# A change to a kernel

A Trainium2 kernel in raw Bass. Each change is traced through the code before it is run; then its result is given, and at the end why.

## The inputs

The reference program's inputs, by name, type and shape:

~~~text
r_bottom_output: float32 [2048, 128]
ids: int32 [2048, 26]
tbl_0: float32 [1000, 128]
tbl_1: float32 [1250, 128]
tbl_2: float32 [1250, 128]
tbl_3: float32 [1250, 128]
tbl_4: float32 [1250, 128]
tbl_5: float32 [1000, 128]
tbl_6: float32 [1250, 128]
tbl_7: float32 [1000, 128]
tbl_8: float32 [1250, 128]
tbl_9: float32 [125000, 128]
tbl_10: float32 [12500, 128]
tbl_11: float32 [1000, 128]
tbl_12: float32 [1250, 128]
tbl_13: float32 [1000, 128]
tbl_14: float32 [1000, 128]
tbl_15: float32 [1000, 128]
tbl_16: float32 [12500, 128]
tbl_17: float32 [1250, 128]
tbl_18: float32 [1000, 128]
tbl_19: float32 [12500, 128]
tbl_20: float32 [1250, 128]
tbl_21: float32 [12500, 128]
tbl_22: float32 [1250, 128]
tbl_23: float32 [1000, 128]
tbl_24: float32 [12500, 128]
tbl_25: float32 [1000, 128]
W_top1: float32 [479, 512]
b_top1: float32 [512]
W_top2: float32 [512, 256]
b_top2: float32 [256]
W_top3: float32 [256, 1]
~~~

## The kernel

This version passes the check below.

~~~python
from contextlib import ExitStack
import numpy as np
import concourse.bass as bass
from concourse import mybir
F32 = mybir.dt.float32
F32R = mybir.dt.float32r
I32 = mybir.dt.int32
ALU = mybir.AluOpType
ACT = mybir.ActivationFunctionType
P = 128
BATCH = 2048
D = 128
NTAB = 26
NF = NTAB + 1
TILES = BATCH // P
TB = 2
BLOCKS = TILES // TB
NB = TB * P
S = 4
Q = P // S
QB = TB * Q
UQ = 16
UNITS = Q // UQ
IN_LAST = (2, 6)
IN_PICK, IN_DENSE = (2, 10), (2, 7)
NB2 = 2 * NB
FP = 32
K = (NF - 1) // 2
FC = 9
PC = FC * K
NC = NF // FC
GW = NF + K
H1, H2 = 512, 256
V = 1000
VP = 125
VC = V // VP
SPLIT = 2
RAW_PARTS = slice(0, 112), slice(112, VP)
SIDE = 5
PICKED = [18, 0, 5, 7, 11, 13, 14, 15, 23, 25]
X = len(PICKED)
assert X == 2 * SIDE
TABLE_AT = [f for f in range(NTAB) if f not in PICKED] + PICKED
X0 = NF - X
R = X0
ORDER = [0] + [f + 1 for f in TABLE_AT]
def cut(start, sizes, end):
    out = []
    for n in sizes:
        out.append(range(start, start + n))
        start += n
    assert start == end
    return out
ROWS = [cut(0, [4, 4, 4, 4, 1], X0), cut(0, [4, 4, 4, 3, 2], X0)]
OWN = cut(0, [2] * SIDE, X)
NEXT = cut(SIDE, [2, 2, 1], X)
PRE = len(OWN) + len(NEXT) - SIDE
HOT = 2
STEPS = [("rows", 0, 0), ("staged", 0), ("staged", 1), ("pick", 0), ("rows", 0, 1),
         ("pick", 1), ("rows", 0, 2), ("pick", 2), ("rows", 0, 3), ("pick", 3), ("rows", 0, 4), ("pick", 4),
         ("dense", 0), ("rows", 1, 0), ("dense", 1), ("rows", 1, 1),
         ("rows", 1, 2), ("dense", 2), ("rows", 1, 3), ("rows", 1, 4), ("dense", 3)]
FIRST_STEPS = [("rows", 0, 0), ("own", 0), ("own", 1), ("rows", 0, 1), ("own", 2), ("rows", 0, 2), ("own", 3),
               ("rows", 0, 3), ("own", 4), ("rows", 0, 4), ("next", 0), ("next", 1),
               ("rows", 1, 0), ("next", 2), ("rows", 1, 1), ("rows", 1, 2), ("rows", 1, 3), ("rows", 1, 4)]
HIGH_AT = {None: (0, 1), ("rows", 0, 0): (2, 3), ("own", 0): (4, 5), ("own", 1): (6,), ("rows", 0, 1): (7,),
           ("own", 2): (8, 9)}
RAWS = 3
LAST_STEPS = STEPS[:STEPS.index(("rows", 1, 0)) + 1] + [
    ("rows", 1, 1), ("rows", 1, 2), ("dense", 1), ("bottom", 0), ("rows", 1, 3), ("rows", 1, 4), ("dense", 2),
    ("dense", 3), ("dense", 0, 0)]
GROUP_KINDS = "pick", "rows", "own", "next"
GROUP_AT = {step: n for n, step in enumerate(s for s in STEPS if s[0] in GROUP_KINDS)}
GROUP_FIRST = {step: n for n, step in enumerate(s for s in FIRST_STEPS if s[0] in GROUP_KINDS)}
GROUPS = len(GROUP_AT)
RING = 3
assert GROUPS % RING == 0 and PRE % RING == 0 and len(GROUP_FIRST) == GROUPS + PRE
assert list(GROUP_AT) == [s for s in LAST_STEPS if s[0] in GROUP_KINDS]
LAST_ROWS = [("rows", t, len(ROWS[t]) - 1) for t in range(TB)]
assert all(GROUP_FIRST[s] <= PRE + GROUP_AT[s] for s in LAST_ROWS)
def group(b, step):
    if b == 0:
        return GROUP_FIRST[step]
    return PRE + GROUPS * b + GROUP_AT[step]
def slot(b, step):
    return (GROUP_FIRST if b == 0 else GROUP_AT)[step] % RING
def feat_end(b, t):
    if b == 0 and t == 0:
        return max(group(0, LAST_ROWS[0]), group(0, ("own", len(OWN) - 1))) + 1
    return group(b, LAST_ROWS[t] if t else ("pick", SIDE - 1)) + 1
def last_pick(b, back=0):
    return group(b, ("pick", SIDE - 1 - back) if b else ("next", len(NEXT) - 1 - back))
MLP = 7
STORES = 2 * 16
SIGNALS = {("pick", 0): (0, 4, 9, 13), ("pairs", 1, 0): (16,), ("pairs", 1, 1): (34,), ("pick", 1): (0, 6, 11),
           ("rows", 0, 2): (2,), ("pick", 2): (4, 9, 14), ("pick", 3): (2, 7, 13), ("pick", 4): (1, 6, 12),
           ("dense", 0): (1,), ("rows", 1, 0): (0,), ("dense", 1): (2, 4, 7), ("pairs", 0, 0): (26,),
           ("pairs", 0, 1): (30, 62), ("rows", 1, 1): (0,), ("dense", 2): (1, 4, 6), ("dense", 3): (0,)}
FIRST_SIGNALS = {**{(kind, p): tuple(n for a in range(len(tables_of[p])) for n in (16 * a + 3, 16 * a + 11))
                    for kind, tables_of in (("own", OWN), ("next", NEXT)) for p in range(len(tables_of))},
                 **{("rows", 1, k): (0,) for k in range(len(ROWS[1]))}}
SIGNALS_BLOCK = sum(len(at) for at in SIGNALS.values())
SIGNALS_FIRST = sum(len(FIRST_SIGNALS.get(step, ())) for step in FIRST_STEPS)
FREE = 7
LATE = TB * (X0 - 1) + X0 - 1 - FREE - SIGNALS_FIRST
assert SIGNALS_BLOCK == TB * (X0 - 1) and set(STEPS[:STEPS.index(("pick", SIDE - 2)) + 1]) <= set(LAST_STEPS)
def signals_ahead(b, t, j):
    if b == 0:
        return (X0 - 1) * t + j - FREE
    late = 0 if b == BLOCKS - 1 and t else LATE
    return SIGNALS_FIRST + SIGNALS_BLOCK * (b - 1) + (j if t else j - (X0 - 1)) + late
RUNS = BLOCKS + 1
LAST_LOADS = [{"sp": [(0, 0), (0, 1), (1, 0), (1, 1), (2, 0), (2, 1)],
               "pool": [(0, 2), (0, 3), (1, 2), (1, 3), (2, 2), (2, 3)]},
              {"sp": [(0, 0), (0, 1), (1, 0), (2, 0)], "pool": [(0, 3), (1, 3), (1, 2), (2, 3)],
               "act": [(0, 2), (1, 1), (2, 1), (2, 2)]}]
for loads_of in LAST_LOADS:
    assert sorted(sum(loads_of.values(), [])) == [(c, s) for c in range(NC) for s in range(S)]
def pair_rows():
    rows = []
    for f in range(NF):
        for k in range(1, K + 1):
            a, b = sorted((ORDER[f], ORDER[(f + k) % NF]))
            rows.append(a * NF - a * (a + 1) // 2 + b - a - 1)
    return rows
def wait(eng, sem, value):
    if value <= 0:
        return
    eng.wait_ge(sem, value)
def tower(nc, bottom, idx_rows, idx_cols, idx_own, idx_next, tables, w1p, w1b, b1, w2, b2, w3, consts, out):
    with ExitStack() as ctx:
        def sb(name, shape, dt=F32):
            return ctx.enter_context(nc.sbuf_tensor(name, shape, dt))
        def sem(name):
            return ctx.enter_context(nc.semaphore(name))
        const = sb("const", [P, P + VC])
        ident = const[:, 0:P]
        w1p_sb = sb("w1p_sb", [PC, NC, H1])
        w1b_sb = sb("w1b_sb", [P, H1])
        w2_sb = sb("w2_sb", [P, H1 // P, H2])
        w3_sb = sb("w3_sb", [P, H2 // P])
        b1_sb = sb("b1_sb", [P, H1 // P])
        b2_sb = sb("b2_sb", [P, H2 // P])
        parts = sb("parts", [VP, X, SPLIT, VC, D], F32R)
        work = sb("work", [P, 2 * VC * D])
        third = sb("third", [VP, VC, D])
        raw = [work[0:VP, n * VC * D:(n + 1) * VC * D].rearrange("p (c d) -> p c d", c=VC) for n in range(RAWS - 1)]
        raw.append(third[:, :, :])
        idx = [sb(f"idx{t}", [P, R - 1], I32) for t in range(TB)]
        rows = [sb(f"rows{t}", [P, R, D]) for t in range(TB)]
        feat = [sb(f"feat{t}", [P, Q, S, NF]) for t in range(TB)]
        ids32 = sb("ids32", [P, (SIDE - 1) * NB2], I32)
        staged = sb("staged", [P, SIDE, TB, P])
        ids_last = sb("ids_last", [P, 2 * NB], I32)
        ids_next = staged[:, :, :, :].rearrange("p f t n -> p (f t n)").bitcast(I32)
        onehot = [sb(f"onehot{h}", [VP, VC, NB2], F32R) for h in range(HOT)]
        gram = sb("gram", [P, NF, QB])
        gram_last = gram[:, :, :].rearrange("p g q -> p (g q)").rearrange("p (t g q) -> p t g q", t=TB, g=NF)
        pairs = sb("pairs", [PC, NC, S, QB])
        pairs_last = [rows[t][0:PC, 0:NC, :].rearrange("p c (s q) -> p c s q", s=S) for t in range(TB)]
        h1 = work[:, 0:H1 // P * NB].rearrange("p (c n) -> p c n", n=NB)
        h2 = work[:, H1 // P * NB:(H1 + H2) // P * NB].rearrange("p (c n) -> p c n", n=NB)
        rest = (H1 + H2) // P * NB
        botT = work[:, rest:rest + NB].rearrange("p (s t q) -> p s t q", s=S, t=TB)
        y = work[0:1, rest + NB:rest + 2 * NB]
        scratch = nc.dram_tensor("scratch", (BLOCKS - 1, P, GW, QB), F32, kind="Internal").ap()
        scratch_last = nc.dram_tensor("scratch_last", (TB, P, GW, Q), F32, kind="Internal").ap()
        turn_ps = ctx.enter_context(nc.psum_tensor("turn_ps", [P, RING, 4, P], F32))
        gram_ps = ctx.enter_context(nc.psum_tensor("gram_ps", [P, 2, 512], F32))
        rows_at = ctx.enter_context(nc.psum_tensor("rows_at", [P, VC], F32))
        mlp_ps = ctx.enter_context(nc.psum_tensor("mlp_ps", [P, 2, 2, NB], F32))
        const_in = sem("const_in")
        weights_in = sem("weights_in")
        raw_in = [sem(f"raw_in{n}") for n in range(RAWS)]
        part_hi = sem("part_hi")
        part_lo = sem("part_lo")
        pad_zero = sem("pad_zero")
        rows_at_in = sem("rows_at_in")
        idx_in = [sem(f"idx_in{t}") for t in range(TB)]
        bottom_in = [sem(f"bottom_in{t}") for t in range(TB)]
        own_in = [sem(f"own_in{n}") for n in range(len(OWN))]
        next_in = sem("next_in")
        ids_in = [sem(f"ids_in{h}") for h in range(2)]
        gathered = [[sem(f"gathered{t}_{k}") for k in range(len(ROWS[t]))] for t in range(TB)]
        step_done = sem("step_done")
        group_done = sem("group_done")
        group_out = sem("group_out")
        staged_out = sem("staged_out")
        onehot_done = sem("onehot_done")
        unit_done = sem("unit_done")
        unit_out = sem("unit_out")
        gram_stored = sem("gram_stored")
        pairs_in = [sem(f"pairs_in{c}") for c in range(NC)]
        last_pairs_by = [{by: [sem(f"last_pairs{t}_{by}{c}") for c in range(NC)] for by in LAST_LOADS[t]}
                         for t in range(TB)]
        bot_done = sem("bot_done")
        mlp_done = sem("mlp_done")
        mlp_out = sem("mlp_out")
        y_stored = sem("y_stored")
        block = ctx.enter_context(nc.Block())
        def pair_rows_of(scratch_of, c, s):
            flat = scratch_of[s * FP:(s + 1) * FP, :, :].rearrange("f g q -> (f g) q")
            at = FC * c * (GW + 1) + 1
            return flat[at:at + FC * (GW + 1), :].rearrange("(f g) n -> f g n", g=GW + 1)[:, 0:K, :]
        def hot(odd, g):
            return onehot[(PRE + SIDE * odd + g) % HOT]
        def load_last_pairs(eng, by, t):
            eng.wait_ge(gram_stored, STORES * (BLOCKS + t))
            for c, s in LAST_LOADS[t][by]:
                eng.dma_start(pairs_last[t][:, c, s, :], pair_rows_of(scratch_last[t], c, s))\
                   .then_inc(last_pairs_by[t][by][c], 16)
        def own_ids(p):
            return ids_last[:, :] if p == len(OWN) - 1 else ids32[:, p * 2 * NB:(p + 1) * 2 * NB]
        @block.sync
        def _(sp):
            def load_ids(b):
                sp.wait_ge(onehot_done, len(OWN) - 1 if b == 1 else PRE + SIDE * b)
                cols = slice(0, (SIDE - 1) * NB2)
                sp.dma_start(ids32[:, cols], idx_cols[b][:, cols].to_broadcast((P, (SIDE - 1) * NB2)))                  .then_inc(ids_in[0], 16)
            def load_late_ids(b):
                sp.wait_ge(onehot_done, PRE + SIDE * b + 1)
                sp.dma_start(ids32[:, 0:NB2], idx_cols[b][:, (SIDE - 1) * NB2:].to_broadcast((P, NB2)))                  .then_inc(ids_in[1], 16)
            def load_tile(b, t):
                T = TB * b + t
                if b:
                    wait(sp, group_done, group(b - 1, LAST_ROWS[t]) + 1)
                sp.dma_start(idx[t][:, :], idx_rows[T]).then_inc(idx_in[t], 16)
                sp.dma_start(rows[t][:, 0, :], bottom[T]).then_inc(bottom_in[t], 16)
            def store_gram(tiles, gram_of, scratch_of):
                sp.wait_ge(unit_out, UNITS * tiles)
                sp.dma_start(scratch_of[:, 0:NF, :], gram_of).then_inc(gram_stored, 16)
                sp.dma_start(scratch_of[:, NF:GW, :], gram_of[:, 0:K, :]).then_inc(gram_stored, 16)
            def load_pairs(stores, pairs_of, scratch_of, bottoms, loaded):
                sp.wait_ge(gram_stored, STORES * stores)
                wait(sp, bot_done, bottoms)
                for c in range(NC):
                    for s in range(S):
                        sp.dma_start(pairs_of(c, s), pair_rows_of(scratch_of, c, s)).then_inc(loaded[c], 16)
            def store_block(b):
                store_gram(TB * (b + 1), gram[:, :, :], scratch[b])
            def load_block(b):
                load_pairs(b + 1, lambda c, s: pairs[:, c, s, :], scratch[b], b + 1, pairs_in)
            def load_raw(n):
                wait(sp, part_lo, n - RAWS + 1)
                rows_of = tables[PICKED[n]].rearrange("(p c) d -> p c d", p=VP)
                for part in RAW_PARTS:
                    sp.dma_start(raw[n % RAWS][part, :, :], rows_of[part, :, :]).then_inc(raw_in[n % RAWS], 16)
            def load_own(p):
                cols = slice(OWN[p].start * NB, OWN[p].stop * NB)
                sp.dma_start(own_ids(p), idx_own[:, cols].to_broadcast((P, 2 * NB))).then_inc(own_in[p], 16)
            load_tile(0, 0)
            sp.dma_start(const[:, :], consts).then_inc(const_in, 16)
            load_own(0)
            load_raw(0)
            load_raw(1)
            load_own(1)
            load_raw(2)
            load_tile(0, 1)
            load_raw(3)
            load_own(2)
            load_raw(4)
            load_own(3)
            load_raw(5)
            load_own(4)
            load_raw(6)
            sp.dma_start(ids_next[:, :], idx_next.to_broadcast((P, SIDE * NB))).then_inc(next_in, 16)
            for n in range(7, X):
                load_raw(n)
            load_ids(1)
            for dst, src in ((w1p_sb, w1p), (w1b_sb, w1b), (w2_sb, w2), (w3_sb, w3), (b1_sb, b1), (b2_sb, b2)):
                sp.dma_start(dst[:], src).then_inc(weights_in, 16)
            load_tile(1, 0)
            load_tile(1, 1)
            def block(b):
                store_block(b - 1)
                load_late_ids(b)
                load_block(b - 1)
                load_tile(b + 1, 0)
                load_ids(b + 1)
                load_tile(b + 1, 1)
            for b in range(1, BLOCKS - 1):
                block(b)
            store_block(BLOCKS - 2)
            load_late_ids(BLOCKS - 1)
            load_block(BLOCKS - 2)
            for t in range(TB):
                store_gram(TB * (BLOCKS - 1) + t + 1, gram_last[:, t, :, :], scratch_last[t])
                load_last_pairs(sp, "sp", t)
            sp.wait_ge(y_stored, 16 * RUNS)
        @block.gpsimd
        def _(pool):
            def gather_tile(b, t):
                pool.wait_ge(idx_in[t], 16 * (b + 1))
                if b:
                    pool.wait_ge(group_done, group(b - 1, LAST_ROWS[t]) + 1)
                for k, rows_of in enumerate(ROWS[t]):
                    for j in rows_of:
                        if j == 0:
                            continue
                        wait(pool, step_done, signals_ahead(b, t, j))
                        pool.indirect_dma_start(
                            rows[t][:, j, :], None, tables[TABLE_AT[j - 1]],
                            bass.IndirectOffsetOnAxis(ap=idx[t][:, j - 1:j], axis=0)).then_inc(gathered[t][k], 16)
            for b in range(BLOCKS):
                for t in range(TB):
                    gather_tile(b, t)
            for t in range(TB):
                load_last_pairs(pool, "pool", t)
        @block.tensor
        def _(pe):
            def group_slot(b, step):
                wait(pe, group_out, group(b, step) - RING + 1)
            def signal(b, step, n, instruction):
                if n in (FIRST_SIGNALS if b == 0 else SIGNALS).get(step, ()):
                    instruction.then_inc(step_done, 1)
                return instruction
            def turn_rows(b, t, k):
                step = "rows", t, k
                group_slot(b, step)
                if k == 0:
                    pe.wait_ge(bottom_in[t], 16 * (b + 1))
                pe.wait_ge(gathered[t][k], 16 * len([j for j in ROWS[t][k] if j]) * (b + 1))
                for a, j in enumerate(ROWS[t][k]):
                    last = signal(b, step, a, pe.transpose(turn_ps[:, slot(b, step), a, :], rows[t][:, j, :], ident))
                last.then_inc(group_done, 1)
            def pick(b, step, x, bank, moving, a=0, pairs_of=None):
                for c in range(VC):
                    for m in range(SPLIT):
                        last = signal(b, step, (VC * a + c) * SPLIT + m,
                                      pe.matmul(bank, parts[:, x, m, c, :], moving[:, c, :],
                                                start=(c == 0 and m == 0), stop=(c == VC - 1 and m == SPLIT - 1)))
                        if pairs_of and c * SPLIT + m in IN_PICK:
                            gram_unit(*pairs_of, IN_PICK.index(c * SPLIT + m))
                return last
            def pick_narrow(kind, p):
                step = kind, p
                tables_of, first = (OWN, 0) if kind == "own" else (NEXT, len(OWN))
                group_slot(0, step)
                pe.wait_ge(onehot_done, first + p + 1)
                for a, x in enumerate(tables_of[p]):
                    pe.wait_ge(part_lo, x + 1)
                    last = pick(0, step, x, turn_ps[:, slot(0, step), 2 * a:2 * a + 2, :],
                                onehot[(first + p) % HOT][:, :, a * NB:(a + 1) * NB], a,
                                pairs_of=(0, 0) if step == ("next", 0) and a == 0 else None)
                last.then_inc(group_done, 1)
            def pick_rows(b, odd, g, n):
                step = "pick", g
                x = g if odd else SIDE + g
                group_slot(b, step)
                pe.wait_ge(onehot_done, PRE + SIDE * b + g + 1)
                pick(b, step, x, turn_ps[:, slot(b, step), 0:n // P, :], hot(odd, g)[:, :, 0:n],
                     pairs_of=(b - 1, 1) if b and g == 0 else None).then_inc(group_done, 1)
            def gram_unit(b, t, part):
                T = TB * b + t
                if part == 0:
                    pe.wait_ge(group_out, feat_end(b, t))
                    pe.wait_ge(staged_out, TB * b + t + 1)
                wait(pe, unit_out, UNITS * T + part - 1)
                for r in range(UQ):
                    for s in range(S):
                        one = feat[t][:, part * UQ + r, s, :]
                        last = pe.matmul(gram_ps[s * FP:s * FP + NF, part % 2, r * NF:(r + 1) * NF], one, one,
                                         start=(r == 0), stop=True, skip_group_check=True)
                        if 0 < T < TILES - 1:
                            signal(None, ("pairs", t, part), S * r + s, last)
                last.then_inc(unit_done, 1)
            def dense(run, layer, t=None):
                n = NB if t is None else P
                if layer == 0:
                    pe.wait_ge(bot_done, run + 1)
                    if t is not None:
                        pe.wait_ge(mlp_out, MLP * run)
                    bot = botT[:, :, :, :].rearrange("d s t q -> d (s t q)") if t is None else botT[:, :, t, :]
                    for j in range(4):
                        last = pe.matmul(mlp_ps[:, j // 2, j % 2, 0:n], w1b_sb[:, j * P:(j + 1) * P], bot,
                                         start=(j % 2 == 0), stop=False, skip_group_check=True)
                        if t is None:
                            signal(None, ("dense", 0), j, last)
                elif layer == 1:
                    for c in range(NC):
                        if t is None:
                            pe.wait_ge(pairs_in[c], 16 * S * (run + 1))
                        else:
                            for by, loads in LAST_LOADS[t].items():
                                pe.wait_ge(last_pairs_by[t][by][c], 16 * len([1 for load in loads if load[0] == c]))
                        chunk = pairs[:, c, :, :] if t is None else pairs_last[t][:, c, :, :]
                        for j in range(4):
                            last = pe.matmul(mlp_ps[:, j // 2, j % 2, 0:n], w1p_sb[:, c, j * P:(j + 1) * P],
                                             chunk.rearrange("p s q -> p (s q)"),
                                             start=False, stop=(c == NC - 1), skip_group_check=True)
                            if c == NC - 1:
                                last.then_inc(mlp_done, 1)
                            elif t is None:
                                signal(None, ("dense", 1), 4 * c + j, last)
                            if t is None and 4 * c + j in IN_DENSE:
                                gram_unit(run + 1, 0, IN_DENSE.index(4 * c + j))
                elif layer == 2:
                    for j in range(2):
                        for c in range(4):
                            if j == 0:
                                pe.wait_ge(mlp_out, MLP * run + max(2, c + 1))
                            last = pe.matmul(mlp_ps[:, j, 0, 0:n], w2_sb[:, c, j * P:(j + 1) * P], h1[:, c, 0:n],
                                             start=(c == 0), stop=(c == 3))
                            if t is None and c < 3:
                                signal(None, ("dense", 2), 4 * j + c, last)
                            if run == BLOCKS - 2 and 4 * j + c in IN_LAST:
                                gram_unit(BLOCKS - 1, 1, IN_LAST.index(4 * j + c))
                        last.then_inc(mlp_done, 1)
                else:
                    for c in range(2):
                        pe.wait_ge(mlp_out, MLP * run + 5 + c)
                        last = pe.matmul(mlp_ps[0:1, 0, 0, 0:n], w3_sb[:, c:c + 1], h2[:, c, 0:n],
                                         start=(c == 0), stop=(c == 1))
                        if t is None and c == 0:
                            signal(None, ("dense", 3), c, last)
                    last.then_inc(mlp_done, 1)
            def block_steps(b, odd, steps, n=NB2):
                for kind, *step in steps:
                    if kind == "pick":
                        pick_rows(b, odd, *step, n)
                    elif kind in ("own", "next"):
                        pick_narrow(kind, *step)
                    elif kind == "rows":
                        turn_rows(b, *step)
                    elif kind == "gram":
                        gram_unit(b - step[0], *step)
                    elif kind == "dense":
                        dense(b - 1 if len(step) == 1 else b, *step)
            pe.wait_ge(const_in, 16)
            pe.wait_ge(pad_zero, 2)
            block_steps(0, 0, FIRST_STEPS)
            pe.wait_ge(weights_in, 16 * 6)
            for i in range(1, BLOCKS // 2):
                block_steps(2 * i - 1, 1, STEPS)
                block_steps(2 * i, 0, STEPS)
            block_steps(BLOCKS - 1, 1, LAST_STEPS, NB)
            for layer in (1, 2, 3):
                dense(BLOCKS - 1, layer, 0)
            for layer in range(4):
                dense(RUNS - 1, layer, 1)
        @block.scalar
        def _(act):
            def staged_copy(b, odd, t):
                wait(act, unit_done, UNITS * (TB * (b - 1) + t + 1))
                wait(act, bot_done, b)
                act.wait_ge(group_out, last_pick(b - 1) + 1)
                at = X0 + (SIDE if odd else 0)
                act.activation(feat[t][:, :, :, at:at + SIDE].rearrange("d q s f -> d f s q"),
                               staged[:, :, t, :].rearrange("d f (s q) -> d f s q", s=S), ACT.Copy)\
                   .then_inc(staged_out, 1)
            def rows_copy(b, t, k):
                step, rows_of = ("rows", t, k), ROWS[t][k]
                act.wait_ge(group_done, group(b, step) + 1)
                wait(act, unit_done, UNITS * (TB * (b - 1) + t + 1))
                wait(act, bot_done, b)
                act.activation(feat[t][:, :, :, rows_of.start:rows_of.stop].rearrange("d q s f -> d f s q"),
                               turn_ps[:, slot(b, step), 0:len(rows_of), :].rearrange("d f (s q) -> d f s q", s=S),
                               ACT.Copy).then_inc(group_out, 1)
            def own_copy(p):
                step, n = ("own", p), len(OWN[p])
                act.wait_ge(group_done, group(0, step) + 1)
                for t in range(TB):
                    last = act.activation(feat[t][:, :, :, X0 + OWN[p].start:X0 + OWN[p].stop]
                                          .rearrange("d q s f -> d f s q"),
                                          turn_ps[:, slot(0, step), :, :]
                                          .rearrange("d (f t) (s q) -> d t f s q", t=TB, s=S)[:, t, :, :, :], ACT.Copy)
                    if t == 0 and p >= len(OWN) - TB:
                        last.then_inc(staged_out, 1)
                last.then_inc(group_out, 1)
            def next_copy(p):
                step, tables_of = ("next", p), NEXT[p]
                act.wait_ge(group_done, group(0, step) + 1)
                act.activation(staged[:, tables_of.start - SIDE:tables_of.stop - SIDE, :, :],
                               turn_ps[:, slot(0, step), 0:TB * len(tables_of), :]
                               .rearrange("d (f t) n -> d f t n", t=TB), ACT.Copy).then_inc(group_out, 1)
            def picks_copy(b, odd, g, n):
                step = "pick", g
                bank = turn_ps[:, slot(b, step), :, :]
                at = X0 + (g if odd else SIDE + g)
                act.wait_ge(group_done, group(b, step) + 1)
                act.wait_ge(staged_out, TB * (b + 1))
                for t in range(TB):
                    last = act.activation(feat[t][:, :, :, at].rearrange("d q s -> d s q"),
                                          bank[:, t, :].rearrange("d (s q) -> d s q", s=S), ACT.Copy)
                if n == NB2:
                    last = act.activation(staged[:, g, :, :], bank[:, TB:2 * TB, :], ACT.Copy)
                last.then_inc(group_out, 1)
            def bottom_copy(run, groups, tiles):
                act.wait_ge(group_out, groups)
                for t in tiles:
                    last = act.activation(botT[:, :, t, :], feat[t][:, :, :, 0].rearrange("d q s -> d s q"), ACT.Copy)
                last.then_inc(bot_done, 1)
            def dense_copy(run, layer, t=None):
                n = NB if t is None else P
                for j in {0: (), 1: range(4), 2: range(4, 6), 3: range(6, 7)}[layer]:
                    act.wait_ge(mlp_done, MLP * run + (j // 2 * 2 + 2 if layer == 1 else j + 1))
                    if layer == 1:
                        last = act.activation(h1[:, j, 0:n], mlp_ps[:, j // 2, j % 2, 0:n], ACT.Relu,
                                              bias=b1_sb[:, j:j + 1])
                    elif layer == 2:
                        last = act.activation(h2[:, j - 4, 0:n], mlp_ps[:, j - 4, 0, 0:n], ACT.Relu,
                                              bias=b2_sb[:, j - 4:j - 3])
                    elif t is None:
                        wait(act, y_stored, 16 * run)
                        last = act.activation(y.rearrange("p (t s q) -> p s t q", s=S, t=TB),
                                              mlp_ps[0:1, 0, 0, :].rearrange("p (s t q) -> p s t q", s=S, t=TB),
                                              ACT.Copy)
                    else:
                        act.wait_ge(y_stored, 16 * run)
                        last = act.activation(y[:, t * P:(t + 1) * P], mlp_ps[0:1, 0, 0, 0:P], ACT.Copy)
                    last.then_inc(mlp_out, 1)
                if layer == 3:
                    samples = slice(0, NB) if t is None else slice(t * P, (t + 1) * P)
                    act.wait_ge(mlp_out, MLP * (run + 1))
                    act.dma_start(out[:, run if t is None else BLOCKS - 1, samples], y[:, samples])\
                       .then_inc(y_stored, 16)
            def block_steps(b, odd, steps, n=NB2):
                for kind, *step in steps:
                    if kind == "rows":
                        rows_copy(b, *step)
                    elif kind == "pick":
                        picks_copy(b, odd, *step, n)
                    elif kind == "own":
                        own_copy(*step)
                    elif kind == "next":
                        next_copy(*step)
                    elif kind == "staged":
                        staged_copy(b, odd, *step)
                    elif kind == "dense":
                        dense_copy(b - 1 if len(step) == 1 else b, *step)
                    elif kind == "bottom":
                        bottom_copy(b, feat_end(b, 0), step)
            def cut_high(n):
                act.wait_ge(raw_in[n % RAWS], 16 * len(RAW_PARTS) * (n // RAWS + 1))
                act.activation(parts[:, n, 0, :, :], raw[n % RAWS], ACT.Copy).then_inc(part_hi, 1)
            for n in HIGH_AT[None]:
                cut_high(n)
            for step in FIRST_STEPS:
                block_steps(0, 0, [step])
                for n in HIGH_AT.get(step, ()):
                    cut_high(n)
            bottom_copy(0, PRE + GROUPS, range(TB))
            act.wait_ge(weights_in, 16 * 6)
            for i in range(1, BLOCKS // 2):
                for odd in (1, 0):
                    b = 2 * i - odd
                    block_steps(b, odd, STEPS)
                    bottom_copy(b, PRE + GROUPS * (b + 1), range(TB))
            block_steps(BLOCKS - 1, 1, LAST_STEPS, NB)
            bottom_copy(RUNS - 1, PRE + GROUPS * BLOCKS, (1,))
            for layer in (1, 2, 3):
                dense_copy(BLOCKS - 1, layer, 0)
            load_last_pairs(act, "act", 1)
            for layer in (1, 2, 3):
                dense_copy(RUNS - 1, layer, 1)
        @block.vector
        def _(dve):
            def compare(onehot_of, ids_of):
                n = onehot_of.shape[2]
                dve.tensor_tensor(onehot_of, ids_of.rearrange("p (o n) -> p o n", o=1).to_broadcast((VP, VC, n)),
                                  rows_at[0:VP, :].rearrange("p (c o) -> p c o", o=1).to_broadcast((VP, VC, n)),
                                  ALU.is_equal).then_inc(onehot_done, 1)
            def own_onehots(p):
                if p >= HOT:
                    dve.wait_ge(group_done, group(0, ("own", p - HOT)) + 1)
                dve.wait_ge(own_in[p], 16)
                compare(onehot[p % HOT][:, :, :], own_ids(p)[0:VP, :])
            def next_onehots(p):
                dve.wait_ge(group_done, group(0, ("own", len(OWN) + p - HOT) if p < HOT else ("next", p - HOT)) + 1)
                dve.wait_ge(next_in, 16)
                cols = slice((NEXT[p].start - SIDE) * NB, (NEXT[p].stop - SIDE) * NB)
                compare(onehot[(len(OWN) + p) % HOT][:, :, 0:cols.stop - cols.start], ids_next[0:VP, cols])
            def onehots(b, odd, g, n):
                dve.wait_ge(ids_in[g // (SIDE - 1)], 16 * b)
                if g >= HOT:
                    dve.wait_ge(group_done, group(b, ("pick", g - HOT)) + 1)
                else:
                    dve.wait_ge(group_done, last_pick(b - 1, HOT - 1 - g) + 1)
                compare(hot(odd, g)[:, :, 0:n], ids32[0:VP, g % (SIDE - 1) * NB2:g % (SIDE - 1) * NB2 + n])
            def gram_copy(T, t, gram_of):
                if t == 0:
                    wait(dve, gram_stored, STORES // TB * T)
                for u in range(UNITS):
                    dve.wait_ge(unit_done, UNITS * T + u + 1)
                    dve.tensor_copy(gram_of[:, :, u * UQ:(u + 1) * UQ],
                                    gram_ps[:, u % 2, 0:UQ * NF].rearrange("p (q g) -> p g q", g=NF))                       .then_inc(unit_out, 1)
            def cut_low(n):
                dve.wait_ge(part_hi, n + 1)
                dve.tensor_tensor(parts[:, n, 1, :, :], raw[n % RAWS], parts[:, n, 0, :, :], ALU.subtract)\
                   .then_inc(part_lo, 1)
            def block_steps(b, odd, last_tile=gram[:, :, 0:Q], n=NB2):
                for g in range(HOT):
                    onehots(b, odd, g, n)
                gram_copy(2 * b - 1, 1, gram[:, :, Q:QB])
                for g in range(HOT, SIDE):
                    onehots(b, odd, g, n)
                gram_copy(2 * b, 0, last_tile)
            for u in range(2):
                dve.memset(gram_ps[:, u, :], 0.0).then_inc(pad_zero, 1)
            dve.wait_ge(const_in, 16)
            dve.tensor_copy(rows_at[:, :], const[:, P:P + VC]).then_inc(rows_at_in, 1)
            dve.wait_ge(rows_at_in, 1)
            for p in range(len(OWN)):
                own_onehots(p)
                for n in OWN[p]:
                    cut_low(n)
            for p in range(len(NEXT)):
                next_onehots(p)
            gram_copy(0, 0, gram[:, :, 0:Q])
            for i in range(1, BLOCKS // 2):
                block_steps(2 * i - 1, 1)
                block_steps(2 * i, 0)
            block_steps(BLOCKS - 1, 1, gram_last[:, 0, :, :], NB)
            gram_copy(TILES - 1, 1, gram_last[:, 1, :, :])
def kernel(**inputs):
    import concourse.bacc as bacc
    from concourse.bass_utils import run_bass_kernel_spmd
    nc = bacc.Bacc("TRN2", target_bir_lowering=False, num_devices=1)
    arrays = {}
    def given(name, a):
        a = np.ascontiguousarray(a)
        arrays[name] = a
        return nc.dram_tensor(name, a.shape, mybir.dt.from_np(a.dtype), kind="ExternalInput").ap()
    ids = np.asarray(inputs["ids"])
    w1 = np.asarray(inputs["W_top1"])
    npairs = NF * K
    bottom = given("bottom", np.asarray(inputs["r_bottom_output"]).reshape(TILES, P, D))
    idx_rows = given("idx_rows", ids[:, TABLE_AT[:R - 1]].reshape(TILES, P, R - 1))
    cols = ids[:, PICKED].reshape(BLOCKS, NB, X).transpose(0, 2, 1)
    two = np.stack([np.stack([cols[b, SIDE * (1 - b % 2):][:SIDE], cols[(b + 1) % BLOCKS, SIDE * (1 - b % 2):][:SIDE]], 1)
                    for b in range(BLOCKS)])
    idx_cols = given("idx_cols", two.reshape(BLOCKS, 1, SIDE * NB2))
    idx_own = given("idx_own", cols[0].reshape(1, X * NB))
    idx_next = given("idx_next", cols[1, SIDE:X].reshape(1, SIDE * NB))
    tables = [given(f"tbl_{f}", inputs[f"tbl_{f}"]) for f in range(NTAB)]
    w1p = given("w1p", w1[pair_rows()].reshape(NC, PC, H1).transpose(1, 0, 2))
    w1b = given("w1b", w1[npairs:])
    b1 = given("b1", np.asarray(inputs["b_top1"]).reshape(H1 // P, P).T)
    w2 = given("w2", np.asarray(inputs["W_top2"]).reshape(H1 // P, P, H2).transpose(1, 0, 2))
    b2 = given("b2", np.asarray(inputs["b_top2"]).reshape(H2 // P, P).T)
    w3 = given("w3", np.asarray(inputs["W_top3"]).reshape(H2 // P, P).T)
    consts = np.zeros((P, P + VC), np.float32)
    consts[:, 0:P] = np.eye(P)
    consts[:, P:] = VC * np.arange(P)[:, None] + np.arange(VC)[None, :]
    consts = given("consts", consts)
    out = nc.dram_tensor("out", (1, BLOCKS, NB), F32, kind="ExternalOutput").ap()
    tower(nc, bottom, idx_rows, idx_cols, idx_own, idx_next, tables, w1p, w1b, b1, w2, b2, w3, consts, out)
    r = run_bass_kernel_spmd(nc, [arrays], core_ids=[0])
    return r.results[0]["out"].reshape(BATCH, 1)
~~~

## The check

Each version is built for the chip and then run in the instruction-level simulator with its race detector on. The run must end, and the outputs must be finite and agree with the reference within bounds. A version can fail by a data race, a semaphore race, a deadlock, NaN or inf, wrong values, a read of memory that it has not written, or a refusal by the build. The simulator fills memory that was never written with NaN and refuses most reads of bytes that still belong to an earlier tile. The race detector takes semaphore waits and drains, with what follows from them, as order. Queue order serves between TensorE's matmuls and transposes, except in the row-tile case below; on another engine it does not order a compute instruction's write after an earlier compute instruction's read, whatever the distance. It also counts as data races, when nothing orders them, two engines on one PSUM bank and 32-partition quadrant, reads included; two matmuls from different row tiles of one tiling mode into one bank and quadrant; and two Pool instructions in which different Q7 cores both read or both write the same 16 partitions, the cores being counted from each operand's start partition. A wait on an engine's compute instruction covers its earlier compute instructions. Most reads of SBUF or PSUM bytes last written under another tensor's name are refused, padding included.

## Change 1, to the kernel above

~~~diff
--- before.py
+++ after.py
@@ -19,12 +19,13 @@
 S = 4
 Q = P // S
 QB = TB * Q
-UQ = 16
+UQ = 8
 UNITS = Q // UQ
+PARTS = 2
 IN_LAST = (2, 6)
 IN_PICK, IN_DENSE = (2, 10), (2, 7)
 NB2 = 2 * NB
-FP = 32
+TWO = 2 * NF
 K = (NF - 1) // 2
 FC = 9
 PC = FC * K
@@ -91,11 +92,12 @@
 def last_pick(b, back=0):
     return group(b, ("pick", SIDE - 1 - back) if b else ("next", len(NEXT) - 1 - back))
 MLP = 7
-STORES = 2 * 16
-SIGNALS = {("pick", 0): (0, 4, 9, 13), ("pairs", 1, 0): (16,), ("pairs", 1, 1): (34,), ("pick", 1): (0, 6, 11),
-           ("rows", 0, 2): (2,), ("pick", 2): (4, 9, 14), ("pick", 3): (2, 7, 13), ("pick", 4): (1, 6, 12),
-           ("dense", 0): (1,), ("rows", 1, 0): (0,), ("dense", 1): (2, 4, 7), ("pairs", 0, 0): (26,),
-           ("pairs", 0, 1): (30, 62), ("rows", 1, 1): (0,), ("dense", 2): (1, 4, 6), ("dense", 3): (0,)}
+STORES = 2 * S * 16
+SIGNALS = {("pick", 0): (0, 8, 11), ("pairs", 1, 0): (7, 30), ("pairs", 1, 1): (9,), ("rows", 0, 1): (1,),
+           ("pick", 1): (4, 9), ("rows", 0, 2): (0,), ("pick", 2): (2, 8, 14), ("pick", 3): (1, 7, 12),
+           ("pick", 4): (1, 7, 13), ("dense", 0): (1,), ("rows", 1, 0): (1,), ("dense", 1): (2, 4, 7),
+           ("pairs", 0, 0): (16,), ("pairs", 0, 1): (13, 30), ("rows", 1, 1): (0,), ("dense", 2): (0, 4, 6),
+           ("dense", 3): (0,)}
 FIRST_SIGNALS = {**{(kind, p): tuple(n for a in range(len(tables_of[p])) for n in (16 * a + 3, 16 * a + 11))
                     for kind, tables_of in (("own", OWN), ("next", NEXT)) for p in range(len(tables_of))},
                  **{("rows", 1, k): (0,) for k in range(len(ROWS[1]))}}
@@ -143,19 +145,19 @@
         b2_sb = sb("b2_sb", [P, H2 // P])
         parts = sb("parts", [VP, X, SPLIT, VC, D], F32R)
         work = sb("work", [P, 2 * VC * D])
-        third = sb("third", [VP, VC, D])
         raw = [work[0:VP, n * VC * D:(n + 1) * VC * D].rearrange("p (c d) -> p c d", c=VC) for n in range(RAWS - 1)]
-        raw.append(third[:, :, :])
         idx = [sb(f"idx{t}", [P, R - 1], I32) for t in range(TB)]
         rows = [sb(f"rows{t}", [P, R, D]) for t in range(TB)]
         feat = [sb(f"feat{t}", [P, Q, S, NF]) for t in range(TB)]
         ids32 = sb("ids32", [P, (SIDE - 1) * NB2], I32)
         staged = sb("staged", [P, SIDE, TB, P])
-        ids_last = sb("ids_last", [P, 2 * NB], I32)
         ids_next = staged[:, :, :, :].rearrange("p f t n -> p (f t n)").bitcast(I32)
         onehot = [sb(f"onehot{h}", [VP, VC, NB2], F32R) for h in range(HOT)]
-        gram = sb("gram", [P, NF, QB])
-        gram_last = gram[:, :, :].rearrange("p g q -> p (g q)").rearrange("p (t g q) -> p t g q", t=TB, g=NF)
+        gram = sb("gram", [P, TWO, QB])
+        spare = gram[:, :, :].rearrange("p g q -> p (g q)")
+        raw.append(spare[0:VP, 0:VC * D].rearrange("p (c d) -> p c d", c=VC))
+        ids_last = spare[:, VC * D:VC * D + 2 * NB].bitcast(I32)
+        gram_last = gram[:, :, :].rearrange("p g q -> p (g q)").rearrange("p (t g q) -> p t g q", t=TB, g=TWO)
         pairs = sb("pairs", [PC, NC, S, QB])
         pairs_last = [rows[t][0:PC, 0:NC, :].rearrange("p c (s q) -> p c s q", s=S) for t in range(TB)]
         h1 = work[:, 0:H1 // P * NB].rearrange("p (c n) -> p c n", n=NB)
@@ -163,8 +165,8 @@
         rest = (H1 + H2) // P * NB
         botT = work[:, rest:rest + NB].rearrange("p (s t q) -> p s t q", s=S, t=TB)
         y = work[0:1, rest + NB:rest + 2 * NB]
-        scratch = nc.dram_tensor("scratch", (BLOCKS - 1, P, GW, QB), F32, kind="Internal").ap()
-        scratch_last = nc.dram_tensor("scratch_last", (TB, P, GW, Q), F32, kind="Internal").ap()
+        scratch = nc.dram_tensor("scratch", (BLOCKS - 1, S, NF + 1, GW, QB), F32, kind="Internal").ap()
+        scratch_last = nc.dram_tensor("scratch_last", (TB, S, NF + 1, GW, Q), F32, kind="Internal").ap()
         turn_ps = ctx.enter_context(nc.psum_tensor("turn_ps", [P, RING, 4, P], F32))
         gram_ps = ctx.enter_context(nc.psum_tensor("gram_ps", [P, 2, 512], F32))
         rows_at = ctx.enter_context(nc.psum_tensor("rows_at", [P, VC], F32))
@@ -199,18 +201,27 @@
         y_stored = sem("y_stored")
         block = ctx.enter_context(nc.Block())
         def pair_rows_of(scratch_of, c, s):
-            flat = scratch_of[s * FP:(s + 1) * FP, :, :].rearrange("f g q -> (f g) q")
+            flat = scratch_of[s, :, :, :].rearrange("f g q -> (f g) q")
             at = FC * c * (GW + 1) + 1
             return flat[at:at + FC * (GW + 1), :].rearrange("(f g) n -> f g n", g=GW + 1)[:, 0:K, :]
         def hot(odd, g):
             return onehot[(PRE + SIDE * odd + g) % HOT]
+        def store_samples(eng, samples, gram_of, scratch_of):
+            for s in samples:
+                at = s % 2 * NF
+                own = slice(s // 2 * 64 + at, s // 2 * 64 + at + NF)
+                eng.dma_start(scratch_of[s, 0:NF, 0:NF, :], gram_of[own, at:at + NF, :]).then_inc(gram_stored, 16)
+                eng.dma_start(scratch_of[s, 0:NF, NF:GW, :], gram_of[own, at:at + K, :]).then_inc(gram_stored, 16)
+        def store_last(eng, t, samples):
+            eng.wait_ge(unit_out, UNITS * (TB * (BLOCKS - 1) + t + 1))
+            store_samples(eng, samples, gram_last[:, t, :, :], scratch_last[t])
         def load_last_pairs(eng, by, t):
             eng.wait_ge(gram_stored, STORES * (BLOCKS + t))
             for c, s in LAST_LOADS[t][by]:
                 eng.dma_start(pairs_last[t][:, c, s, :], pair_rows_of(scratch_last[t], c, s))\
                    .then_inc(last_pairs_by[t][by][c], 16)
         def own_ids(p):
-            return ids_last[:, :] if p == len(OWN) - 1 else ids32[:, p * 2 * NB:(p + 1) * 2 * NB]
+            return ids_last if p == len(OWN) - 1 else ids32[:, p * 2 * NB:(p + 1) * 2 * NB]
         @block.sync
         def _(sp):
             def load_ids(b):
@@ -226,18 +237,15 @@
                     wait(sp, group_done, group(b - 1, LAST_ROWS[t]) + 1)
                 sp.dma_start(idx[t][:, :], idx_rows[T]).then_inc(idx_in[t], 16)
                 sp.dma_start(rows[t][:, 0, :], bottom[T]).then_inc(bottom_in[t], 16)
-            def store_gram(tiles, gram_of, scratch_of):
-                sp.wait_ge(unit_out, UNITS * tiles)
-                sp.dma_start(scratch_of[:, 0:NF, :], gram_of).then_inc(gram_stored, 16)
-                sp.dma_start(scratch_of[:, NF:GW, :], gram_of[:, 0:K, :]).then_inc(gram_stored, 16)
+            def store_block(b):
+                sp.wait_ge(unit_out, UNITS * TB * (b + 1))
+                store_samples(sp, range(S), gram, scratch[b])
             def load_pairs(stores, pairs_of, scratch_of, bottoms, loaded):
                 sp.wait_ge(gram_stored, STORES * stores)
                 wait(sp, bot_done, bottoms)
                 for c in range(NC):
                     for s in range(S):
                         sp.dma_start(pairs_of(c, s), pair_rows_of(scratch_of, c, s)).then_inc(loaded[c], 16)
-            def store_block(b):
-                store_gram(TB * (b + 1), gram[:, :, :], scratch[b])
             def load_block(b):
                 load_pairs(b + 1, lambda c, s: pairs[:, c, s, :], scratch[b], b + 1, pairs_in)
             def load_raw(n):
@@ -272,19 +280,19 @@
             load_tile(1, 0)
             load_tile(1, 1)
             def block(b):
+                load_late_ids(b)
                 store_block(b - 1)
-                load_late_ids(b)
                 load_block(b - 1)
                 load_tile(b + 1, 0)
                 load_ids(b + 1)
                 load_tile(b + 1, 1)
             for b in range(1, BLOCKS - 1):
                 block(b)
+            load_late_ids(BLOCKS - 1)
             store_block(BLOCKS - 2)
-            load_late_ids(BLOCKS - 1)
             load_block(BLOCKS - 2)
             for t in range(TB):
-                store_gram(TB * (BLOCKS - 1) + t + 1, gram_last[:, t, :, :], scratch_last[t])
+                store_last(sp, t, (0, 1))
                 load_last_pairs(sp, "sp", t)
             sp.wait_ge(y_stored, 16 * RUNS)
         @block.gpsimd
@@ -305,6 +313,7 @@
                 for t in range(TB):
                     gather_tile(b, t)
             for t in range(TB):
+                store_last(pool, t, (2, 3))
                 load_last_pairs(pool, "pool", t)
         @block.tensor
         def _(pe):
@@ -330,7 +339,7 @@
                                       pe.matmul(bank, parts[:, x, m, c, :], moving[:, c, :],
                                                 start=(c == 0 and m == 0), stop=(c == VC - 1 and m == SPLIT - 1)))
                         if pairs_of and c * SPLIT + m in IN_PICK:
-                            gram_unit(*pairs_of, IN_PICK.index(c * SPLIT + m))
+                            gram_part(*pairs_of, IN_PICK.index(c * SPLIT + m))
                 return last
             def pick_narrow(kind, p):
                 step = kind, p
@@ -350,20 +359,22 @@
                 pe.wait_ge(onehot_done, PRE + SIDE * b + g + 1)
                 pick(b, step, x, turn_ps[:, slot(b, step), 0:n // P, :], hot(odd, g)[:, :, 0:n],
                      pairs_of=(b - 1, 1) if b and g == 0 else None).then_inc(group_done, 1)
-            def gram_unit(b, t, part):
+            def gram_part(b, t, part):
                 T = TB * b + t
                 if part == 0:
                     pe.wait_ge(group_out, feat_end(b, t))
                     pe.wait_ge(staged_out, TB * b + t + 1)
-                wait(pe, unit_out, UNITS * T + part - 1)
-                for r in range(UQ):
-                    for s in range(S):
-                        one = feat[t][:, part * UQ + r, s, :]
-                        last = pe.matmul(gram_ps[s * FP:s * FP + NF, part % 2, r * NF:(r + 1) * NF], one, one,
-                                         start=(r == 0), stop=True, skip_group_check=True)
-                        if 0 < T < TILES - 1:
-                            signal(None, ("pairs", t, part), S * r + s, last)
-                last.then_inc(unit_done, 1)
+                for n in range(UNITS // PARTS):
+                    u = part * UNITS // PARTS + n
+                    wait(pe, unit_out, UNITS * T + u - 1)
+                    for r in range(UQ):
+                        for h in range(2):
+                            two = feat[t][:, u * UQ + r, 2 * h:2 * h + 2, :]
+                            last = pe.matmul(gram_ps[h * 64:h * 64 + TWO, u % 2, r * TWO:(r + 1) * TWO], two, two,
+                                             start=(r == 0), stop=True, skip_group_check=True)
+                            if 0 < T < TILES - 1:
+                                signal(None, ("pairs", t, part), 2 * (n * UQ + r) + h, last)
+                    last.then_inc(unit_done, 1)
             def dense(run, layer, t=None):
                 n = NB if t is None else P
                 if layer == 0:
@@ -393,7 +404,7 @@
                             elif t is None:
                                 signal(None, ("dense", 1), 4 * c + j, last)
                             if t is None and 4 * c + j in IN_DENSE:
-                                gram_unit(run + 1, 0, IN_DENSE.index(4 * c + j))
+                                gram_part(run + 1, 0, IN_DENSE.index(4 * c + j))
                 elif layer == 2:
                     for j in range(2):
                         for c in range(4):
@@ -404,7 +415,7 @@
                             if t is None and c < 3:
                                 signal(None, ("dense", 2), 4 * j + c, last)
                             if run == BLOCKS - 2 and 4 * j + c in IN_LAST:
-                                gram_unit(BLOCKS - 1, 1, IN_LAST.index(4 * j + c))
+                                gram_part(BLOCKS - 1, 1, IN_LAST.index(4 * j + c))
                         last.then_inc(mlp_done, 1)
                 else:
                     for c in range(2):
@@ -423,7 +434,7 @@
                     elif kind == "rows":
                         turn_rows(b, *step)
                     elif kind == "gram":
-                        gram_unit(b - step[0], *step)
+                        gram_part(b - step[0], *step)
                     elif kind == "dense":
                         dense(b - 1 if len(step) == 1 else b, *step)
             pe.wait_ge(const_in, 16)
@@ -579,11 +590,11 @@
                 compare(hot(odd, g)[:, :, 0:n], ids32[0:VP, g % (SIDE - 1) * NB2:g % (SIDE - 1) * NB2 + n])
             def gram_copy(T, t, gram_of):
                 if t == 0:
-                    wait(dve, gram_stored, STORES // TB * T)
+                    wait(dve, gram_stored, STORES // 2 * T)
                 for u in range(UNITS):
                     dve.wait_ge(unit_done, UNITS * T + u + 1)
                     dve.tensor_copy(gram_of[:, :, u * UQ:(u + 1) * UQ],
-                                    gram_ps[:, u % 2, 0:UQ * NF].rearrange("p (q g) -> p g q", g=NF))                       .then_inc(unit_out, 1)
+                                    gram_ps[:, u % 2, 0:UQ * TWO].rearrange("p (q g) -> p g q", g=TWO))                       .then_inc(unit_out, 1)
             def cut_low(n):
                 dve.wait_ge(part_hi, n + 1)
                 dve.tensor_tensor(parts[:, n, 1, :, :], raw[n % RAWS], parts[:, n, 0, :, :], ALU.subtract)\
~~~

### Trace

1. The diff in order.
   - Constants: `UQ` 16→8, so `UNITS` is 32/8 = 4. `PARTS = 2` is new, and `FP` gives way to `TWO` = 54.
   - `STORES` becomes 2·4·16 = 128, and `SIGNALS` is rewritten.
   - SBUF: `third` and `ids_last` become views of `gram`, which grows to [P, 54, 64].
   - DRAM: the scratch tensors gain axes S and NF+1. `pair_rows_of` indexes by `s`.
   - `store_samples` and `store_last` are new, and `own_ids` is adjusted.
   - SP: `store_block` is rewritten, and `load_late_ids` moves ahead of it. Pool gains `store_last`.
   - PE: `gram_unit` becomes `gram_part`, with two units per call and 54×54 outputs. Its three callers are renamed, as is the call for kind "gram".
   - DVE: `gram_copy` changes its widths and its `gram_stored` value.

2. Space in bytes per partition:
   - const 544, w1p 6144, w1b 2048, w2 4096, w3/b1/b2 32: 12864.
   - parts 81920, work 8192, idx 128, rows 17408, feat 27648: running total 148160.
   - ids32 8192, staged 5120, onehots 32768, gram 13824, pairs 3072: total 211136.
   - About 208 KiB is usable, so the sum fits with about 1,700 left. The PSUM banks stay 3+2+1+2 = 8.

3. Are the new matmul operands legal and in range? `two` is [128, 2, 27], which is contiguous, giving 54 columns. Outputs start at partitions 0 and 64 and end at 53 and 117. Columns reach 8·54 = 432 ≤ 512, inside one bank. `start=(r == 0)` for h=0 clears quadrants 0 and 1, and for h=1 quadrants 2 and 3. The Trainium skill's PSUM page gives the zero region as bank × written quadrants, so neither clears the other. Partitions 54–63 and 118–127 hold the zeros of `dve.memset(gram_ps[:, u, :], 0.0)`, so the full-height copy reads written data.

4. Are values stored correctly? For s=3, `at` = 27 and `own` = 91:118, which is h=1's second diagonal block. `pair_rows_of` at c=2 covers rows 739 to 1108 of 28·40 = 1120. Its `[:, 0:K, :]` keeps columns f+1..f+13 ≤ 39, all written by the two stores. The layout holds.

5. Do the views in `gram` race at the start? `cut_low(8)` reads `raw[2]` and `own_onehots(4)` reads `ids_last`, both in `gram`. PE's own 4 waits `onehot_done` 5 and then `part_lo` 9 and 10, all before next 0. The first `gram_copy` waits `unit_done` 1, which PE raises inside next 0. That chain orders both DVE reads, and through `part_hi` the ACT reads, before the write. `load_raw(8)` is covered through `raw_in`. No race here.

6. Signals: the counts are 3+2+1+1+2+1+3+3+3+1+1+3+1+2+1+3+1 = 32 = TB·16, which satisfies the assertion. Pair indices run 0..31. The unit-closing indices 15 and 31 carry no signal. In a middle block, row (0,4) needs 6 signals and 7 come by ("rows",0,1). Row (1,4) needs 22, and 27 come by the end of dense 1. The gathers are fed.

7. `gram_stored`: `gram_copy(2b, 0)` waits 64·2b = 128b, which is exactly the b earlier block stores. Last tiles: Pool's first store follows `unit_out` ≥ 60, which follows the copy that waited 896. Each tile then adds 64 from SP and 64 from Pool. Tile 1 stores follow each engine's wait on 1024. No different set of increments can meet a wait.

8. Moving `load_late_ids(b)`: it waits `onehot_done` PRE+5b+1, after the g=0 compare of the columns it overwrites. `store_block(b-1)` still waits `unit_out` 8b. Those copies come after onehots 0 and 1, which do not need the late ids. This order is free.

9. Does splitting each part into two units ask for a copy too early? The line is `wait(pe, unit_out, UNITS * T + u - 1)`. For T=0:
   - part 0: u=0 gives −1 and u=1 gives 0, both skipped by `if value <= 0`.
   - part 1: u=2 gives 1 and u=3 gives 2, both real waits.

   In the old code part 1 was u=1 with value 0, so tile 0 waited for no copy at all. This is new.

10. Where does PE run part 1 of tile 0? `pick_narrow` passes `pairs_of=(0, 0) if step == ("next", 0) and a == 0`. Inside `pick`, `IN_PICK = (2, 10)` calls `gram_part(0, 0, 0)` after index 2 and `gram_part(0, 0, 1)` after index 10. The latter precedes the rest of table 5, all of table 6, and `last.then_inc(group_done, 1)` of next 0. PE therefore needs `unit_out` ≥ 1 before next 0 can be signalled.

11. Who raises `unit_out`? Only `gram_copy` on DVE. Its first call, `gram_copy(0, 0, gram[:, :, 0:Q])`, stands after `for p in range(len(NEXT)): next_onehots(p)`, with `len(NEXT)` = 3. For p=0 and p=1 the waits are groups own 3 and own 4, already signalled. For p=2, `p < HOT` is false, so the wait is `group_done ≥ group(0, ("next", 0)) + 1`.
    - PE, inside next 0: waits `unit_out` ≥ 1 from DVE's first copy.
    - DVE, at `next_onehots(2)`: waits for the `group_done` of next 0, raised by PE after that wait.

    Can another increment satisfy either? Groups run in order on PE: own 4, rows(0,4), then next 0, so `group_done` stops one short. `unit_out` is 0. Both queues are in order, and no hunk moves the DVE `gram_copy` call. The cycle is closed on every schedule.

12. Would later tiles stall too? In block b, pick 0 holds tile 2b−1. DVE reaches `gram_copy(2b-1, ...)` after onehots 0 and 1, whose waits are groups of block b−1. Those do not need pick 0 to finish. Tile 2b sits in dense 1, after pick 4, and onehots 2–4 wait at most for pick 2. Only tile 0 is caught.

13. Weighing: layout, space, stores and signals close. The one fault is the certain cycle between PE in next 0 and DVE at `next_onehots(2)`, met in block 0 before any output. The forecast is a deadlock.

Verdict before the run: it deadlocks (chance of passing: 3 in 100).

### Result

The version deadlocked.

~~~text
DeadlockException: Deadlock detected!
simulate(): machine quiescent with 50 timeline(s) still parked — deadlock:
  core 0 I-102: parked on SemWait { wait: SyncWait { sync_type: semaphore, id: 132, ant_name: Some("group_done"), wait_mode: sem_ge_imm, wait_value: Some(18), wait_reg: None }, receive_overhead_ns: 0 }
  core 0 I-1679: parked on SemWait { wait: SyncWait { sync_type: semaphore, id: 137, ant_name: Some("unit_out"), wait_mode: sem_ge_imm, wait_value: Some(1), wait_reg: None }, receive_overhead_ns: 29 }
  core 0 I-4273: parked on SemWait { wait: SyncWait { sync_type: semaphore, id: 132, ant_name: Some("group_done"), wait_mode: sem_ge_imm, wait_value: Some(11), wait_reg: None }, receive_overhead_ns: 8 }
[cut]
~~~

## Trying a fix

Step 11 found this cycle: `unit_out` 1 is PE's wait inside next 0, and `group_done` 11 is what `next_onehots(2)` needs. DVE must copy tile 0 before that wait, yet after the onehots of next 0 and 1. The list is cut.

~~~diff
--- before.py
+++ after.py
@@ -616,7 +616,9 @@
                 for n in OWN[p]:
                     cut_low(n)
-            for p in range(len(NEXT)):
+            for p in range(HOT):
                 next_onehots(p)
             gram_copy(0, 0, gram[:, :, 0:Q])
+            for p in range(HOT, len(NEXT)):
+                next_onehots(p)
             for i in range(1, BLOCKS // 2):
                 block_steps(2 * i - 1, 1)
~~~

All four units of tile 0 lie inside next 0, which needs only `onehot_done` 6, so DVE can finish its copies and PE can signal group 11. The copies now write `gram` earlier, but `unit_done` 1 still follows PE's waits for `onehot_done` 5 and `part_lo` 10, covering `ids_last` and `raw[2]`. No count or size changes. The remaining risk is a fault in the later blocks or the last stores that the deadlock hid. Chance of passing: 88 in 100.

The patched version stopped with an error in the simulator.

~~~text
RuntimeError: Attempt to update semaphore #138 gram_stored in software dma but it must start at 0 and instead its value is 912
~~~

### A second try, on top of the first

The first fault is gone and a hidden one shows: the run now reaches the last tiles' stores. The message says that a software DMA may update `gram_stored` only if it starts at 0, and it stood at 912. SP's seven `store_block` calls give 7 · 128 = 896, and 912 is one 16 more. `store_last(pool, t, (2, 3))` brought it about: Pool's DMAs are software-generated and `store_samples` makes them increment SP's semaphore. Step 7 checked only the counts and their order. The Trainium skill's DMA page asks for a dedicated semaphore at 0 at first use. Pool's stores need one, here `last_stored`, and `load_last_pairs` must wait for both. Pool's gathers and pair loads already have their own, so no other printed place shares one.

~~~diff
--- before.py
+++ after.py
@@ -193,4 +193,5 @@
         unit_out = sem("unit_out")
         gram_stored = sem("gram_stored")
+        last_stored = sem("last_stored")
         pairs_in = [sem(f"pairs_in{c}") for c in range(NC)]
         last_pairs_by = [{by: [sem(f"last_pairs{t}_{by}{c}") for c in range(NC)] for by in LAST_LOADS[t]}
@@ -207,15 +208,16 @@
         def hot(odd, g):
             return onehot[(PRE + SIDE * odd + g) % HOT]
-        def store_samples(eng, samples, gram_of, scratch_of):
+        def store_samples(eng, samples, gram_of, scratch_of, stored):
             for s in samples:
                 at = s % 2 * NF
                 own = slice(s // 2 * 64 + at, s // 2 * 64 + at + NF)
-                eng.dma_start(scratch_of[s, 0:NF, 0:NF, :], gram_of[own, at:at + NF, :]).then_inc(gram_stored, 16)
-                eng.dma_start(scratch_of[s, 0:NF, NF:GW, :], gram_of[own, at:at + K, :]).then_inc(gram_stored, 16)
-        def store_last(eng, t, samples):
+                eng.dma_start(scratch_of[s, 0:NF, 0:NF, :], gram_of[own, at:at + NF, :]).then_inc(stored, 16)
+                eng.dma_start(scratch_of[s, 0:NF, NF:GW, :], gram_of[own, at:at + K, :]).then_inc(stored, 16)
+        def store_last(eng, t, samples, stored):
             eng.wait_ge(unit_out, UNITS * (TB * (BLOCKS - 1) + t + 1))
-            store_samples(eng, samples, gram_last[:, t, :, :], scratch_last[t])
+            store_samples(eng, samples, gram_last[:, t, :, :], scratch_last[t], stored)
         def load_last_pairs(eng, by, t):
-            eng.wait_ge(gram_stored, STORES * (BLOCKS + t))
+            eng.wait_ge(gram_stored, STORES * (BLOCKS - 1) + STORES // 2 * (t + 1))
+            eng.wait_ge(last_stored, STORES // 2 * (t + 1))
             for c, s in LAST_LOADS[t][by]:
                 eng.dma_start(pairs_last[t][:, c, s, :], pair_rows_of(scratch_last[t], c, s))\
@@ -240,5 +242,5 @@
             def store_block(b):
                 sp.wait_ge(unit_out, UNITS * TB * (b + 1))
-                store_samples(sp, range(S), gram, scratch[b])
+                store_samples(sp, range(S), gram, scratch[b], gram_stored)
             def load_pairs(stores, pairs_of, scratch_of, bottoms, loaded):
                 sp.wait_ge(gram_stored, STORES * stores)
@@ -293,5 +295,5 @@
             load_block(BLOCKS - 2)
             for t in range(TB):
-                store_last(sp, t, (0, 1))
+                store_last(sp, t, (0, 1), gram_stored)
                 load_last_pairs(sp, "sp", t)
             sp.wait_ge(y_stored, 16 * RUNS)
@@ -314,5 +316,5 @@
                     gather_tile(b, t)
             for t in range(TB):
-                store_last(pool, t, (2, 3))
+                store_last(pool, t, (2, 3), last_stored)
                 load_last_pairs(pool, "pool", t)
         @block.tensor
~~~

`last_stored` is 0 at Pool's first store and only Pool raises it. Each last tile adds 64 to either semaphore, so the waits are 960 and 1024 on `gram_stored`, 64 and 128 on `last_stored`. SP and Pool each pass both waits of tile 0 before storing tile 1, so no later increment can stand in for one counted. DVE's highest wait, 896, still counts only block stores. The remaining risk is a fault in the last tile or its values. Chance of passing: 90 in 100.

The patched version passed the check.

The patched version passes, so both faults are cured; it was not run on a chip. The third onehot now follows tile 0's copies. "yet after the onehots of next 0 and 1" asks too much: TensorE needs only next 0's onehots there, so the copies could also precede `next_onehots(1)`. "DVE must copy tile 0 before that wait" asks too much as well: tile 0's waits go no higher than `unit_out` 2, so only the first two of its four copies must come before it. "needs only `onehot_done` 6" leaves out the group slot, `part_lo`, `group_out` and `staged_out`; none depends on `next_onehots(2)`.

## Why change 1 failed

The rule for the cycle is from the code: each engine's wait can be met only by an increment that stands behind the other's wait. The same VectorE order stands in the original kernel. There `UNITS` was 2, so tile 0's last unit waited for 0, which `if value <= 0` skips.

The rule for the second fault is stated by the message and by the DMA page named in the second try: a semaphore that a software DMA raises must be at 0 at its first such use. Before the change SP alone raised `gram_stored`, and Pool's DMAs raised only semaphores of their own.

A chip would hang on the cycle as well. The Trainium skill's page on debugging hangs names unsatisfiable semaphore waits as a cause.

The trace in hindsight. The forecast of a deadlock was right, by the real cause. Steps 9 to 11 decided it: new waits for 1 and 2 in tile 0, their place inside ("next", 0), and VectorE's third onehot ahead of the first copy.

That VectorE's wait closes the cycle follows from the code and from the first repair, after which the run went on to the last tiles' stores. "The one fault" in step 13, and its statement that the stores close, are false: Pool's new stores raised a semaphore that SP had already raised. Step 7 counted the increments of `gram_stored` rightly but did not ask which kind of DMA makes them. Step 12's claim that only tile 0 is caught rests on the code, where onehots 2 to 4 wait at most for pick 2, and the patched version's pass agrees with it.

To carry over. When a change splits work into more units over the same two PSUM banks, recompute the first tile's back-pressure waits. For any that is no longer skipped, check that the copying engine can reach its copy without waiting for the group in which the producer now stalls. When it also moves stores to Pool, give Pool's DMAs a semaphore that no other engine raises, and let every reader of what both engines stored wait for both.
